# A change to a kernel

A Trainium2 kernel in Tile. Each change is traced through the code before it is run; then its result is given, and at the end why.

## The inputs

From the reference program:

~~~python
kernel_name = 'mk_recurrent_d1_jaxref_r8_0770d9'
_drawn_inputs = setup_inputs
def setup_inputs(seed: int=0):
    np.random.seed(seed)
    _w = jnp.asarray
    def _L0_attn_setup():
        import jax, jax.numpy as jnp
        import numpy as np
        K_FACTOR = 0.5
        key = jax.random.key(seed)
        k1, k2, k3, k4 = jax.random.split(key, 4)
        B, S, H, I = (1, 256, 512, 1376)
        x = jax.random.normal(k1, (B, S, H), dtype=jnp.float32)
        w_gate = jax.random.normal(k2, (I, H), dtype=jnp.float32) * 0.02
        w_up = jax.random.normal(k3, (I, H), dtype=jnp.float32) * 0.02
        w_down = jax.random.normal(k4, (H, I), dtype=jnp.float32) * 0.02
        return {'x': x, 'w_gate': w_gate, 'w_up': w_up, 'w_down': w_down}
    _L0_attn_in = _L0_attn_setup()
    def _L0_ffn_setup():
        import jax, jax.numpy as jnp
        import numpy as np
        DIM = 512
        INTER = 128
        E = 16
        GROUPS = 4
        LIM = 2
        K = 2
        SHARED_INTER = 2 * INTER
        SCALE = 1.0
        key = jax.random.key(seed)
        ks = jax.random.split(key, 16)
        def n(k, shape, s=0.02):
            return jax.random.normal(k, shape, jnp.float32) * s
        return {'x': jax.random.normal(ks[0], (1, 256, DIM), jnp.float32), 'router_w': n(ks[1], (DIM, E)), 'router_b': n(ks[2], (E,)), 'router_bias': n(ks[3], (E,), 1.0), 'ew1': n(ks[4], (E, DIM, INTER)), 'eb1': n(ks[5], (E, INTER)), 'ew2': n(ks[6], (E, DIM, INTER)), 'eb2': n(ks[7], (E, INTER)), 'ew3': n(ks[8], (E, INTER, DIM)), 'eb3': n(ks[9], (E, DIM)), 'sw1': n(ks[10], (DIM, SHARED_INTER)), 'sb1': n(ks[11], (SHARED_INTER,)), 'sw2': n(ks[12], (DIM, SHARED_INTER)), 'sb2': n(ks[13], (SHARED_INTER,)), 'sw3': n(ks[14], (SHARED_INTER, DIM)), 'sb3': n(ks[15], (DIM,))}
    _L0_ffn_in = _L0_ffn_setup()
    _d = {'L0_attn_x': _L0_attn_in['x'], 'L0_attn_w_gate': _L0_attn_in['w_gate'], 'L0_attn_w_up': _L0_attn_in['w_up'], 'L0_attn_w_down': _L0_attn_in['w_down'], 'L0_ffn_router_w': _L0_ffn_in['router_w'], 'L0_ffn_router_b': _L0_ffn_in['router_b'], 'L0_ffn_router_bias': _L0_ffn_in['router_bias'], 'L0_ffn_ew1': _L0_ffn_in['ew1'], 'L0_ffn_eb1': _L0_ffn_in['eb1'], 'L0_ffn_ew2': _L0_ffn_in['ew2'], 'L0_ffn_eb2': _L0_ffn_in['eb2'], 'L0_ffn_ew3': _L0_ffn_in['ew3'], 'L0_ffn_eb3': _L0_ffn_in['eb3'], 'L0_ffn_sw1': _L0_ffn_in['sw1'], 'L0_ffn_sb1': _L0_ffn_in['sb1'], 'L0_ffn_sw2': _L0_ffn_in['sw2'], 'L0_ffn_sb2': _L0_ffn_in['sb2'], 'L0_ffn_sw3': _L0_ffn_in['sw3'], 'L0_ffn_sb3': _L0_ffn_in['sb3']}
    _x0 = _d['L0_attn_x']
    _d['L0_attn_x'] = jax.random.normal(jax.random.fold_in(jax.random.key(seed), 1), (4, 256, 512), dtype=_x0.dtype)
    del _x0
    return _d
def setup_inputs(seed=0):
    import zlib
    import numpy as np
    out = dict(_drawn_inputs(seed))
    spreads = {}
    factors = {}
    for name, (base, spread) in spreads.items():
        noise = np.random.default_rng([zlib.crc32(name.encode()), seed]).standard_normal(out[name].shape)
        drawn = base * np.exp(spread * noise) if base else spread * noise
        out[name] = jnp.asarray(drawn.astype(out[name].dtype))
    for name, factor in factors.items():
        out[name] = (out[name] * factor).astype(out[name].dtype)
    return out
~~~

## The kernel

This version passes the check below. Parts that the changes do not touch are left out, as marked.

~~~python
from contextlib import ExitStack
import concourse.bass as bass
import concourse.tile as tile
from concourse import mybir
from concourse.bass import ts
from concourse.masks import make_identity
from concourse._compat import with_exitstack
F32 = mybir.dt.float32
F16 = mybir.dt.float16
BF16 = mybir.dt.bfloat16
I32 = mybir.dt.int32
AF = mybir.ActivationFunctionType
# ... lines 13 to 16 left out
P = 128
H = 512
HC = H // P
I = 1376
IC = (I + P - 1) // P
K_DROP = I // 2
N_TOK = 1024
HALF = 512
TPH = HALF // P
E = 16
NG = 4
EPG = E // NG
NCH = E + 2
EPS = 1e-5
NEG = -3.0e38
COLS = [(0, 512), (512, 512), (1024, I - 1024)]
AIM = K_DROP + 3.5
C0 = 0.78
DENS = 0.6135
NEAR = 3.6**2
GAINS = (1.0, 1.0, 0.5, 0.5, 0.5)
ROW_BUFS = 4
X_BUFS = 4
WA = 4 * N_TOK + 14 * P
SLOTS = 2
# ... lines 42 to 48 stand in the diff
    ctx: ExitStack,
    tc: tile.TileContext,
    x: bass.AP,
    wg: bass.AP,
    wu: bass.AP,
    wd: bass.AP,
    wexp: bass.AP,
    bcols: bass.AP,
    b3: bass.AP,
    rw: bass.AP,
    rb: bass.AP,
    rbias: bass.AP,
    out: bass.AP,
):
    nc = tc.nc
    const = ctx.enter_context(tc.tile_pool(name="const", bufs=1))
    big = ctx.enter_context(tc.tile_pool(name="big", bufs=1))
    rows = ctx.enter_context(tc.tile_pool(name="rows", bufs=1))
    work = ctx.enter_context(tc.tile_pool(name="work", bufs=2))
    small = ctx.enter_context(tc.tile_pool(name="small", bufs=2))
    route = ctx.enter_context(tc.tile_pool(name="route", bufs=1))
    dram = ctx.enter_context(tc.tile_pool(name="dram", bufs=2, space=DRAM))
    ps = ctx.enter_context(tc.tile_pool(name="ps", bufs=4, space=PSUM))
    ps_y = ctx.enter_context(tc.tile_pool(name="ps_y", bufs=4, space=PSUM))
    def psum(name):
        return ps.tile([P, 512], F32, tag="mm", name=name)
    NT = N_TOK // P
    x_sb = big.tile([P, NT, H], F32, tag="x", name="x_sb")
    for t in range(NT):
        nc.sync.dma_start(x_sb[:, t, :], x[ts(t, P), :])
    wg_sb = big.tile([P, HC, I], F32, tag="wg", name="wg_sb")
    for c in range(HC):
        nc.sync.dma_start(wg_sb[:, c, :], wg[ts(c, P), :])
    rw_sb = const.tile([P, HC, E], F32, tag="rw", name="rw_sb")
    nc.gpsimd.dma_start(rw_sb, rw)
    rb_sb = const.tile([P, E], F32, tag="rb", name="rb_sb")
    nc.gpsimd.dma_start(rb_sb, rb.partition_broadcast(P))
# ... lines 86 to 89 left out
    b3_sb = const.tile([E + 1, H], F32, tag="b3", name="b3_sb")
    nc.gpsimd.dma_start(b3_sb, b3)
    wu_sb = big.tile([P, HC, I], F32, tag="wu", name="wu_sb")
    wd_sb = big.tile([P, IC, H], F32, tag="wd", name="wd_sb")
    def load_down_weights():
        for c in range(HC):
            nc.gpsimd.dma_start(wu_sb[:, c, :], wu[ts(c, P), :])
# ... lines 97 to 111 left out
    xnT = big.tile([P, HC, N_TOK], F32, tag="xnT", name="xnT")
    mv = const.tile([P, NT, 2], F32, tag="mv", name="mv")
    rstd = const.tile([P, NT], F32, tag="rstd", name="rstd")
    def layernorm(half):
# ... lines 116 to 120 left out
        r = rstd[:, t0 : t0 + TPH]
# ... lines 122 to 125 left out
        nc.scalar.activation(sd, var, AF.Sqrt, bias=eps_sb)
# ... lines 127 to 131 left out
        nc.vector.tensor_scalar(q, q, -0.5, 1.5, ALU.mult, ALU.add)
# ... lines 133 to 165 left out
    def router(half):
# ... lines 167 to 178 left out
        lg = route.tile([P, TPH, E], F32, tag="lg", name=f"lg{half}")
# ... lines 180 to 218 left out
    def gate_proj(t):
        s = rows.tile([P, I], F32, tag="s", name=f"s{t}", bufs=5)
        a = rows.tile([P, I], F32, tag="a", name=f"a{t}", bufs=4)
        for lo, n in COLS:
            pz = psum(f"pz{t}_{lo}")
# ... lines 224 to 236 left out
    class Search:
        def __init__(self, tiles, on_act, name):
            self.tiles, self.on_act, self.name = tiles, on_act, name
            self.cand = small.tile([P, len(tiles)], I32, tag=f"cand{on_act}", name=f"cand{name}")
            nc.vector.memset(self.cand.bitcast(F32), 2.0)
            self.bit = 30
        def count(self, i, cnt, c):
            junk = work.tile([P, I], BF16, tag="junk_d", name=f"jd{self.name}_{i}", bufs=1)
            nc.vector.tensor_scalar(
                junk, self.tiles[i], c, None, ALU.is_lt, ALU.add, accum_out=cnt
            )
        def step(self):
# ... lines 249 to 253 left out
            cnt = small.tile([P, n], F32, tag=f"cnt{self.on_act}", name=f"cnt{self.name}_{b}")
            cf = self.cand.bitcast(F32)
            for i in range(n):
                if self.on_act:
                    junk = work.tile([P, I], BF16, tag="junk_a", name=f"ja{self.name}_{b}_{i}", bufs=1)
                    nc.scalar.activation(
# ... lines 260 to 262 left out
                        bias=cf[:, i : i + 1],
                        scale=-1.0,
                        accum_out=cnt[:, i : i + 1],
# ... lines 266 to 277 left out
        def finish(self):
# ... lines 279 to 281 left out
            if self.on_act:
                one = small.tile([P, n], I32, tag="one", name=f"one{self.name}")
# ... lines 284 to 286 left out
                cnt = small.tile([P, n], F32, tag="cntx", name=f"cntx{self.name}")
# ... lines 288 to 293 left out
    def drop_smallest(t, s, a, thr):
        junk = work.tile([P, I], BF16, tag="junk_d", name=f"jl{t}", bufs=1)
        below = small.tile([P, 1], F32, tag="below", name=f"below{t}")
        nc.vector.tensor_scalar(junk, a, thr, None, ALU.is_lt, ALU.add, accum_out=below)
# ... lines 298 to 399 left out
    S, A = {}, {}
# ... lines 401 to 443 left out
):
    nc = tc.nc
    NT = N_TOK // P
    NP = NT // 2
    const = ctx.enter_context(tc.tile_pool(name="const", bufs=1))
    big = ctx.enter_context(tc.tile_pool(name="big", bufs=1))
    rows = ctx.enter_context(tc.tile_pool(name="rows", bufs=1))
    work = ctx.enter_context(tc.tile_pool(name="work", bufs=2))
    small = ctx.enter_context(tc.tile_pool(name="small", bufs=2))
    route = ctx.enter_context(tc.tile_pool(name="route", bufs=1))
# ... lines 454 to 457 left out
    def load_x(t, again=""):
        xt = work.tile([P, H], F32, tag="x", name=f"x{again}{t}", bufs=X_BUFS)
        nc.sync.dma_start(xt, x[ts(t, P), :])
        return xt
    wg_sb = big.tile([P, HC * GW], F32, tag="wA", name="wg_sb").rearrange("p (c n) -> p c n", c=HC)
    wg_v = wg.rearrange("(c p) n -> p c n", p=P)
    GQ = GW // 4
    UQ = I // 4
    def load_wg(q):
        hi = min((q + 1) * GQ, I)
        nc.sync.dma_start(wg_sb[:, :, q * GQ : hi], wg_v[:, :, q * GQ : hi])
    X = {0: load_x(0)}
    load_wg(0)
    X[NP] = load_x(NP)
# ... lines 472 to 475 left out
    for t in (1, NP + 1):
        X[t] = load_x(t)
    zeros = work.tile([P, HALF], F32, tag="m", name="zeros")
# ... lines 479 to 484 left out
    nc.scalar.activation(zeros[:, :1], zeros[:, :1], AF.Silu)
    ident = const.tile([P, P], F32, tag="ident", name="ident")
    make_identity(nc, ident)
    rb_sb = const.tile([P, E], F32, tag="rb", name="rb_sb")
    nc.gpsimd.dma_start(rb_sb, rb.partition_broadcast(P))
# ... lines 490 to 495 left out
    def iota(n, step, base, mult, name):
        v = const.tile([P, n], F32, tag=name, name=name)
        nc.gpsimd.iota(
            v, [[step, n]], base=base, channel_multiplier=mult, allow_small_or_imprecise_dtypes=True
# ... lines 500 to 505 left out
    xs = big.tile([P, 7, 2, HALF], F32, tag="xs", name="xs")
    mv = const.tile([P, NP, 2, 2], F32, tag="mv", name="mv")
    rstd = const.tile([P, NP, 2], F32, tag="rstd", name="rstd")
    def stats(j, k):
        st = small.tile([P, 6], F32, tag="st", name=f"st{j}_{k}")
        nc.vector.bn_stats(st, X[j + NP * k])
        nc.vector.bn_aggr(mv[:, j, k, :], st)
    def scale(j, k, n):
        r = rstd[:, j, k : k + n]
        ve = small.tile([P, n], F32, tag="ve", name=f"ve{j}_{k}")
        nc.vector.tensor_single_scalar(ve, mv[:, j, k : k + n, 1], EPS, ALU.add)
        ri = r.bitcast(I32)
        nc.vector.tensor_single_scalar(ri, ve.bitcast(I32), 1, ALU.logical_shift_right)
        nc.vector.tensor_scalar(ri, ri, -1.0, float(0x5F3759DF), ALU.mult, ALU.add)
        q = small.tile([P, n], F32, tag="q", name=f"q{j}_{k}")
        for _ in range(3):
            nc.vector.tensor_mul(q, r, r)
            nc.vector.tensor_mul(q, q, ve)
            nc.vector.tensor_scalar(q, q, -0.5, 1.5, ALU.mult, ALU.add)
            nc.vector.tensor_mul(r, r, q)
    def centred(j, k, scaled=True):
        xn = work.tile([P, H], F32, tag="xn", name=f"xn{j + NP * k}")
        mean = mv[:, j, k, 0:1]
        if scaled:
            nc.vector.tensor_scalar(
                xn, X[j + NP * k], mean, rstd[:, j, k : k + 1], ALU.subtract, ALU.mult
            )
        else:
            nc.vector.tensor_scalar(xn, X[j + NP * k], mean, None, ALU.subtract)
        return xn
    def turn(j, k, xn):
        pt = psum(f"pt{j + NP * k}")
        for c in range(HC):
            nc.tensor.transpose(pt[:, ts(c, P)], xn[:, ts(c, P)], ident)
        nc.scalar.copy(
            xs[:, 2 * k : 2 * k + 2, :, ts(j, P)],
            pt.rearrange("p (b c n) -> p b c n", b=2, c=2),
        )
    def sums(j):
        def blk(b):
            return xs[:, b, :, ts(j, P)]
        nc.vector.tensor_add(blk(S1), blk(A21), blk(A22))
# ... lines 548 to 558 stand in the diff
            return psum(f"p{which}{self.name}")[:, : self.n]
        def copy(self, which):
            v = work.tile([P, HALF], F32, tag=which, name=f"{which}{self.name}")[:, : self.n]
            nc.scalar.copy(v, self.al)
            return v
        def m1(self):
            self.al = self.acc("al")
            self.mm(self.al, A11, "b11", True)
            self.m = self.copy("m")
        def m6(self):
            self.mm(self.al, S2, "t2", False)
            self.u = self.copy("u")
        def m7(self):
            self.be = self.acc("be")
            self.mm(self.be, S3, "b12", True)
        def m5(self):
            self.mm(self.al, S1, "t1", False)
            self.v = self.copy("v")
        def c22(self):
            self.out22()
        def m2(self):
            self.de = self.acc("de")
            self.mm(self.de, A12, "b21", True)
            self.out11()
        def m3(self):
            self.mm(self.al, S4, "b22", False)
            self.out12()
# ... lines 586 to 591 stand in the diff
        for i, (a, b) in enumerate(terms):
            nc.tensor.matmul(
                acc, a, b, start=first and i == 0, stop=i == len(terms) - 1,
                skip_group_check=not first,
            )
    def tsum(tag, n, name):
        return big.tile([P, GW], F32, tag=tag, name=name)[:, : 2 * n].rearrange(
            "p (c n) -> p c n", c=2
        )
    def blocks(w, n, names):
        d = {"b11": w[:, 0:2, :n], "b21": w[:, 2:4, :n], "b12": w[:, 0:2, n:], "b22": w[:, 2:4, n:]}
        for k in ("t1", "t2", "t4"):
            d[k] = tsum(k, n, f"{k}{names}")
        return d
    KEYS = ("b11", "b21", "b12", "b22", "t1", "t2", "t4")
    def sum_quarter(d, lo, n, eng):
        weight_sums(eng, *(d[k][:, :, lo : lo + n] for k in KEYS))
    lg = route.tile([P, NT, E], F32, tag="lg", name="lg")
    asum = const.tile([P, NT], F32, tag="asum", name="asum")
    S, A = {}, {}
    for j in range(NP):
        for k in range(2):
            S[j + NP * k] = rows.tile([P, GW], F32, tag=f"s{j}_{k}", name=f"s{j}_{k}")
    class Columns(Unit):
        def __init__(self, name, d, j, q, n, half):
            self.name, self.d, self.j, self.q, self.n = f"{name}{j}_{q}", d, j, q, n
            self.top, self.bot = S[j], S[j + NP]
            self.l, self.r = slice(q * n, (q + 1) * n), slice(half + q * n, half + (q + 1) * n)
        def mm(self, acc, blk, key, first):
            lo = self.q * self.n
            mul_acc(
                acc,
                [
                    (xs[:, blk, c, ts(self.j, P)], self.d[key][:, c, lo : lo + self.n])
# ... lines 626 to 629 left out
    class Gate(Columns):
        def out22(self):
            nc.vector.tensor_tensor(self.bot[:, self.r], self.be, self.v, ALU.add)
        def out11(self):
            nc.vector.tensor_tensor(self.top[:, self.l], self.de, self.m, ALU.add)
        def out12(self):
            hi = min(self.r.stop, I)
            n = hi - self.r.start
            nc.scalar.activation(self.top[:, self.r.start : hi], self.al[:, :n], AF.Silu)
            if hi == I:
                nc.vector.tensor_tensor(lg[:, self.j, :], self.al[:, n:], rb_sb, ALU.add)
        def out21(self):
            nc.vector.tensor_tensor(self.bot[:, self.l], self.be, self.u, ALU.add)
            if self.q:
                nc.vector.tensor_tensor(lg[:, self.j + NP, :], self.bot[:, I:], rb_sb, ALU.add)
        def done(self):
            if self.q:
                half = GW // 2
                nc.scalar.activation(self.top[:, :half], self.top[:, :half], AF.Silu)
                nc.scalar.activation(self.bot[:, :I], self.bot[:, :I], AF.Silu)
    def gate_plain(t, q):
        n, j, k = GQ, t % NP, t // NP
        pz = psum(f"pz{t}_{q}")[:, :n]
        mul_acc(
            pz,
            [
                (xs[:, 2 * k + c // 2, c % 2, ts(j, P)], wg_sb[:, c, q * n : (q + 1) * n])
                for c in range(HC)
            ],
            True,
        )
        hi = min((q + 1) * n, I)
# ... lines 662 to 674 stand in the diff
            t = j + NP * k
            A[t] = rows.tile([P, I], F32, tag="row", name=f"a{t}", bufs=ROW_BUFS)
            nc.scalar.activation(
                A[t], S[t][:, :I], AF.Abs, accum_out=asum[:, 2 * j + k : 2 * j + k + 1]
            )
            yield
    def search(j):
        n, t0 = 2, 2 * j
        a = [A[j], A[j + NP]]
        def col(name, m=n):
# ... lines 685 to 724 stand in the diff
            )
            yield
            nc.vector.max(v[:, i, :], w)
            yield
        nc.vector.tensor_scalar(cnt, cnt, 0.5, I / 2, ALU.mult, ALU.add)
        def b8(ap):
            return ap.unsqueeze(2).to_broadcast([P, n, 8])
        hit = small.tile([P, n, 8], F32, tag="hit", name=f"hit{j}")
        nc.vector.tensor_tensor(
            hit, iota8.unsqueeze(1).to_broadcast([P, n, 8]), b8(cnt), ALU.is_equal
        )
        nc.vector.tensor_mul(hit, hit, v)
        thr = col("thr")
        nc.vector.tensor_reduce(thr, hit, AX.X, ALU.add)
        nc.vector.tensor_tensor(hit, v, b8(thr), ALU.is_gt)
        over = col("over")
        nc.vector.tensor_reduce(over, hit, AX.X, ALU.add)
        nc.vector.scalar_tensor_tensor(over, over, float(K_DROP), cnt, ALU.add, ALU.is_equal)
        nc.vector.scalar_tensor_tensor(over, thr, 0.0, over, ALU.is_gt, ALU.mult)
        nc.vector.tensor_scalar(bad[:, t0 : t0 + n], over, -1.0, 1.0, ALU.mult, ALU.add)
        yield
        for i in range(n):
            s = S[j + NP * i][:, :I]
            nc.vector.scalar_tensor_tensor(
                s, a[i], thr[:, i : i + 1], s, ALU.is_gt, ALU.mult
            )
            yield
    def bc(ap, n):
        return ap.unsqueeze(2).to_broadcast([P, NT, n])
    def top2(v, n, tag):
        w = order[:, E - n :].unsqueeze(1).to_broadcast([P, NT, n])
        marks = []
        for step in range(2):
            m = route.tile([P, NT], F32, tag="tm", name=f"tm{tag}{step}")
            nc.vector.tensor_reduce(m, v, AX.X, ALU.max)
            yield
            pr = route.tile([P, NT, n], F32, tag=f"pr{n}", name=f"pr{tag}{step}")
            nc.vector.tensor_tensor(pr, v, bc(m, n), ALU.is_equal)
            nc.vector.tensor_tensor(pr, pr, w, ALU.mult)
            f = route.tile([P, NT], F32, tag="tf", name=f"tf{tag}{step}")
            nc.vector.tensor_reduce(f, pr, AX.X, ALU.max)
            oh = route.tile([P, NT, n], F32, tag=f"oh{n}_{step}", name=f"oh{tag}{step}")
            nc.vector.tensor_tensor(oh, pr, bc(f, n), ALU.is_equal)
            marks.append(oh)
            yield
            if step == 0:
                v2 = route.tile([P, NT, n], F32, tag="lg" if n == E else f"v2{n}", name=f"v2{tag}")
                nc.vector.scalar_tensor_tensor(v2, oh, NEG, v, ALU.mult, ALU.add)
                v = v2
        both = route.tile([P, NT, n], F32, tag=f"both{n}", name=f"both{tag}")
        nc.vector.tensor_add(both, marks[0], marks[1])
        return both
    def scores():
        mx = route.tile([P, NT], F32, tag="mx", name="mx")
        nc.vector.tensor_reduce(mx, lg, AX.X, ALU.max)
        nc.vector.tensor_tensor(lg, lg, bc(mx, E), ALU.subtract)
        sc = route.tile([P, NT, E], F32, tag="sc", name="sc")
        nc.scalar.activation(sc, lg, AF.Exp)
        yield
        yield
        sm = route.tile([P, NT], F32, tag="sm", name="sm")
        nc.vector.tensor_reduce(sm, sc, AX.X, ALU.add)
        nc.vector.reciprocal(sm, sm)
        nc.vector.tensor_tensor(sc, sc, bc(sm, E), ALU.mult)
        nc.vector.tensor_tensor(
            sc, sc, rbias_sb.unsqueeze(1).to_broadcast([P, NT, E]), ALU.add
        )
        return sc
    slots, mix, routed_w = [], [], []
# ... lines 794 to 799 left out
    def routing():
        sc = yield from scores()
        yield
        gm = route.tile([P, NT, NG], F32, tag="gm", name="gm")
        nc.vector.tensor_reduce(
            gm, sc.rearrange("p t (g e) -> p t g e", g=NG), AX.X, ALU.max
        )
        keep = yield from top2(gm, NG, "g")
        nc.vector.tensor_scalar(keep, keep, -1.0, -NEG, ALU.add, ALU.mult)
        mk = route.tile([P, NT, E], F32, tag="mk", name="mk")
        nc.vector.tensor_tensor(
            mk.rearrange("p t (g e) -> p (t g) e", g=NG),
            sc.rearrange("p t (g e) -> p (t g) e", g=NG),
            keep.rearrange("p t g -> p (t g)").unsqueeze(2).to_broadcast([P, NT * NG, EPG]),
            ALU.add,
        )
        yield
        both = yield from top2(mk, E, "e")
        for _ in range(3):
            yield
        pc = psum("pc")
        nc.tensor.matmul(
            pc[:, : NT * E], ones, both.rearrange("p t e -> p (t e)"), start=True, stop=True
        )
        yield
        yield
        use = route.tile([P, E], F32, tag="use", name="use")
        nc.vector.tensor_reduce(
            use, pc[:, : NT * E].rearrange("p (t e) -> p e t", t=NT), AX.X, ALU.add
        )
        nc.vector.scalar_tensor_tensor(use, use, 0.0, order, ALU.is_gt, ALU.mult)
        first = route.tile([P, 8], F32, tag="first", name="first")
        nc.vector.max(first, use)
        nc.vector.tensor_single_scalar(
            bad[:, NT : NT + 1], first[:, SLOTS : SLOTS + 1], 0.0, ALU.is_gt
        )
        back = route.tile([P, SLOTS], F32, tag="back", name="back")
        nc.vector.tensor_single_scalar(back, first[:, :SLOTS], -3.0 * P, ALU.mult)
# ... lines 838 to 841 left out
        nc.vector.tensor_scalar(
            grow, first[:, :SLOTS], -1.0, expid[:, 0:1], ALU.mult, ALU.add
        )
        for j in range(SLOTS):
            w = w12(f"r{j}")
            for k in range(2):
                fetch(w[:, ts(k, H)], w_rows, wrow[:, j, k : k + 1])
            routed_w.append(w)
        for j in range(SLOTS):
            b3r = work.tile([P, H], F32, tag="xn", name=f"b3r{j}")
            fetch(b3r, b3, grow[:, j : j + 1])
            b = route.tile([P, 2], F32, tag=f"bs{j}", name=f"bs{j}")
            gs = route.tile([P, NT], F32, tag=f"gs{j}", name=f"gs{j}")
            slots.append((wrow[:, j, 2:3], b))
            mix.append((gs, b3r))
        yield
        gates = both
        nc.vector.tensor_mul(gates, both, sc)
        for j in range(SLOTS):
            mark = route.tile([P, E], F32, tag="mark", name=f"mark{j}")
            nc.vector.tensor_scalar(mark, use, first[:, j : j + 1], None, ALU.is_equal)
            for k in range(2):
                tmp = route.tile([P, E], F32, tag="btmp", name=f"btmp{j}{k}")
                nc.vector.scalar_tensor_tensor(
                    tmp, bcols_sb[:, k * NCH : k * NCH + E], 1.0, mark, ALU.mult, ALU.mult,
                    accum_out=slots[j][1][:, k : k + 1],
                )
            pick = route.tile([P, NT, E], F32, tag="mk", name=f"pick{j}")
            nc.vector.tensor_tensor(
                pick, gates, mark.unsqueeze(1).to_broadcast([P, NT, E]), ALU.mult
            )
            nc.vector.tensor_reduce(mix[j][0], pick, AX.X, ALU.add)
            yield
    class Up(Columns):
        def times(self, s, acc, part):
            nc.vector.tensor_tensor(part, acc, part, ALU.add)
            nc.gpsimd.tensor_tensor(s, s, part, ALU.mult)
        def out22(self):
            self.times(self.bot[:, self.r], self.be, self.v)
        def out11(self):
            self.times(self.top[:, self.l], self.de, self.m)
        def out12(self):
            s = self.top[:, self.r]
            nc.vector.tensor_mul(s, s, self.al)
        def out21(self):
            self.times(self.bot[:, self.l], self.be, self.u)
    class Expert(Unit):
        n = HALF
        def __init__(self, name, w, b1, b2, i):
            self.name, self.b1, self.b2, self.i = name, b1, b2, i
            at = {"b12": 0, "b22": 1, "b11": 2, "b21": 3, "t1": 4, "t2": 5, "t4": 6}
            self.d = {
                k: w[:, 2 * P * i : 2 * P * (i + 1)].rearrange("p (c n) -> p c n", c=2)
                for k, i in at.items()
            }
        def prepare(self):
            weight_sums(nc.vector, *(self.d[k] for k in KEYS))
        def mm(self, acc, blk, key, first):
            mul_acc(acc, [(self.d[key][:, c, :], xs[:, blk, c, :]) for c in range(2)], first)
# ... lines 901 to 911 stand in the diff
            nc.vector.tensor_mul(self.hb, self.hb, self.u)
    def experts_out(t, g, ex):
        def down_expert(name, which):
# ... lines 915 to 924 stand in the diff
        for j, (gs, b3r) in enumerate(mix):
            py = down_expert(f"r{j}", ex[2 + j : 3 + j])
            nc.vector.scalar_tensor_tensor(g, py, gs[:, t : t + 1], g, ALU.mult, ALU.add)
            yield
        nc.scalar.activation(g, g, AF.Silu)
    def turn_product(t, sT):
        s = S[t]
        for c0 in range(0, IC, 4):
            n = min(4, IC - c0)
            pt = psum(f"ps{t}_{c0}")
            for c in range(c0, c0 + n):
                w = min(P, I - c * P)
                nc.tensor.transpose(pt[:w, ts(c - c0, P)], s[:, c * P : c * P + w], ident)
# ... lines 938 to 942 left out
            if full < n:
                w = I - (c0 + full) * P
                nc.scalar.copy(sT[:w, c0 + full, :], pt[:w, ts(full, P)])
    def finish(t, g, sT, xt, pieces=1):
        for k in range(pieces):
            cols = ts(k, H // pieces)
            po = psum(f"po{t}_{k}")[:, : H // pieces]
            terms = []
            for c in range(IC):
                w = min(P, I - c * P)
                terms.append((sT[:w, c, :], wd_sb[:w, c, cols]))
            mul_acc(po, terms, True)
            nc.vector.tensor_mul(g[:, cols], po, g[:, cols])
            add = nc.gpsimd if pieces == 1 else nc.vector
# ... lines 957 to 981 stand in the diff
    warm(256)
    scale(0, 0, 1)
    gate_plain(0, 0)
    stats(0, 1)
# ... lines 986 to 995 stand in the diff
    for i in range(2):
        nc.sync.dma_start(shared_w[i][:, : 2 * H], wexp[E + i, :, : 2 * H])
    wu_sb = big.tile([P, IC * H], F32, tag="wB", name="wu_sb")[:, : HC * I].rearrange(
        "p (c n) -> p c n", c=HC
# ... lines 1000 to 1026 stand in the diff
        b1, b2 = bcols_sb[:, e : e + 1], bcols_sb[:, NCH + e : NCH + e + 1]
        shared.append(Expert(f"s{i}", shared_w[i], b1, b2, i))
    routed, hid, w3, b3s, du = [], [], [], [], {}
    def make_routed(i):
        b = slots[i][1]
        routed.append(Expert(f"r{i}", routed_w[i], b[:, 0:1], b[:, 1:2], 2 + i))
        routed[i].prepare()
    def gate(j, q):
        return 0.35, lambda: Gate("g", dg, j, q, GQ, GW // 2)
    def up(j, q):
# ... lines 1037 to 1043 stand in the diff
    plan += [up(j, q) for j in range(2, NP) for q in range(2)]
    end = PERIOD * len(plan)
# ... lines 1046 to 1062 stand in the diff
        moe = big.tile([P, HC * GW], F32, tag="wA", name="moe")
        hid.extend(moe[:, ts(i, N_TOK)] for i in range(4))
        for i in range(2):
            w3.append(moe[:, 4 * N_TOK + i * H : 4 * N_TOK + (i + 1) * H])
            nc.sync.dma_start(w3[i], wexp[E + i, :, 2 * H :])
        du.update(blocks(wu_sb, I // 2, "u"))
# ... lines 1069 to 1076 stand in the diff
    def fetch_w3():
        w = w12("w3")
        for i in range(SLOTS):
            w3.append(w[:, ts(i, H)])
            fetch(w3[2 + i], w_rows, slots[i][0])
        b3s.append(w[:, 2 * H : 3 * H])
        nc.sync.dma_start(b3s[0], b3[E].partition_broadcast(P))
    at(r_at + 13, fetch_w3)
    tiles = [j + NP * k for j in range(NP) for k in range(2)]
# ... lines 1086 to 1100 stand in the diff
            share, make = plan[slot // PERIOD]
            lines[slot] = make()
        for begun, unit in list(lines.items()):
            for part, k in AT.items():
                if begun + k == slot:
# ... lines 1106 to 1116 stand in the diff
        nc.sync.dma_start(
            wd_sb[:, c0:c1, :], wd[c0 * P : c1 * P, :].rearrange("(c p) h -> p c h", p=P)
        )
    nc.sync.dma_start(wd_sb[: I - full * P, full, :], wd[full * P :, :])
    flat = big.tile([P, 7, 2, HALF], F32, tag="xs", name="sT").rearrange("p b c n -> p (b c n)")
    sT = [
        flat[:, i * IC * P : (i + 1) * IC * P].rearrange("p (c n) -> p c n", c=IC)
        for i in range(5)
# ... lines 1125 to 1131 stand in the diff
            turn_product(tiles[i + 1], sT[(i + 1) % len(sT)])
        if i + 3 < NT:
            again[tiles[i + 3]] = load_x(tiles[i + 3], "r")
        finish(t, y[t], sT[i % len(sT)], again[t], pieces=2 if i == NT - 1 else 1)
# ... lines 1136 to 1141 stand in the diff
            nc.vector.tensor_reduce(worst, bad, AX.X, ALU.add)
            pf = psum("pf")
            nc.tensor.matmul(pf[:1, :1], worst, ones[:, 0:1], start=True, stop=True)
            nc.vector.tensor_single_scalar(flag[:1, :], pf[:1, :1], 0.0, ALU.is_gt)
def swiglu_topk_gated_by_moe_kernel(
    tc: tile.TileContext,
    x: bass.AP,
    wg: bass.AP,
    wu: bass.AP,
    wd: bass.AP,
    wexp: bass.AP,
    bcols: bass.AP,
    b3: bass.AP,
    rw: bass.AP,
    rb: bass.AP,
    rbias: bass.AP,
    out: bass.AP,
):
    nc = tc.nc
    args = (x, wg, wu, wd, wexp, bcols, b3, rw, rb, rbias, out)
    with ExitStack() as keep:
        pool = keep.enter_context(tc.tile_pool(name="flag", bufs=1))
# ... lines 1164 to 1168 left out
def _layout(inputs):
    import numpy as np
    a = {k: np.asarray(v) for k, v in inputs.items()}
    def experts(routed, shared):
        sh = shared.reshape(H, 2, P).transpose(1, 0, 2)
        w = np.concatenate([routed, sh], 0)
        return w.reshape(NCH, HC, P, P).transpose(0, 2, 1, 3).reshape(NCH, P, H)
    w3 = np.concatenate([a["L0_ffn_ew3"], a["L0_ffn_sw3"].reshape(2, P, H)], 0)
    wexp = np.concatenate(
        [
            experts(a["L0_ffn_ew1"], a["L0_ffn_sw1"]),
            experts(a["L0_ffn_ew2"], a["L0_ffn_sw2"]),
            w3,
# ... lines 1182 to 1193 left out
    arrays = {
        "x": a["L0_attn_x"].reshape(N_TOK, H),
# ... lines 1196 to 1206 left out
def kernel(**inputs):
    import concourse.bacc as _bacc
    import concourse.tile as _tile
    from concourse import mybir as _mybir
    from concourse.bass_utils import run_bass_kernel_spmd as _run
    nc = _bacc.Bacc("TRN2", target_bir_lowering=False, num_devices=1)
    arrays, args = {}, []
    for name, a in _layout(inputs).items():
        arrays[f"in_{name}_dram"] = a
        args.append(
            nc.dram_tensor(f"in_{name}_dram", a.shape, _mybir.dt.from_np(a.dtype), kind="ExternalInput").ap()
        )
    args.append(nc.dram_tensor("out_0_dram", (N_TOK, H), F32, kind="ExternalOutput").ap())
# ... lines 1220 to 1223 left out
~~~

## The check

Each version is built for the chip and then run in the instruction-level simulator with its race detector on. The run must end, and the outputs must be finite and agree with the reference within bounds. A version can fail by a data race, a semaphore race, a deadlock, NaN or inf, wrong values, a read of memory that it has not written, or a refusal by the build. The simulator fills memory that was never written with NaN and refuses most reads of bytes that still belong to an earlier tile. Tile gives a tile its slot at its first write; tiles of one tag take their slots in the order in which the code first writes them, while other ready work may be reordered; a deadlock over slots is found when the kernel is built. The race detector takes semaphore waits and drains, with what follows from them, as order. Queue order serves between TensorE's matmuls and transposes, except in the row-tile case below; on another engine it does not order a compute instruction's write after an earlier compute instruction's read, whatever the distance. It also counts as data races, when nothing orders them, two engines on one PSUM bank and 32-partition quadrant, reads included; two matmuls from different row tiles of one tiling mode into one bank and quadrant; and two Pool instructions in which different Q7 cores both read or both write the same 16 partitions, the cores being counted from each operand's start partition. A wait on an engine's compute instruction covers its earlier compute instructions. Most reads of SBUF or PSUM bytes last written under another tensor's name are refused, padding included.

## Change 1, to the kernel above

~~~diff
--- before.py
+++ after.py
@@ -42,7 +42,7 @@
 GW = I + E
 A11, A12, A21, A22, S1, S2, S4 = range(7)
 S3 = A21
-AT = {"m1": 0, "m6": 3, "m7": 4, "m5": 6, "c22": 7, "m2": 8, "m3": 9, "m4": 12, "done": 13}
+AT = {"m1": 0, "m6": 3, "m7": 4, "m5": 6, "c22": 7, "m2": 8, "m3": 9, "more": 11, "m4": 12, "done": 13}
 PERIOD = 7
 @with_exitstack
 def general_path(
@@ -548,11 +548,9 @@
         nc.vector.tensor_sub(blk(S2), blk(S1), blk(A11))
         nc.vector.tensor_sub(blk(S3), blk(A11), blk(A21))
         nc.vector.tensor_sub(blk(S4), blk(A12), blk(S2))
-    def weight_sums(eng, b11, b21, b12, b22, t1, t2, t4):
-        eng.tensor_sub(t1, b12, b11)
-        eng.tensor_sub(t2, b22, t1)
-        eng.tensor_sub(t4, b21, t2)
-        eng.tensor_sub(b12, b22, b12)
+    def weight_sums(eng, b11, b21, b12, b22, t1, t2, t4, since=0, upto=4):
+        for v, a, b in ((t1, b12, b11), (t2, b22, t1), (t4, b21, t2), (b12, b22, b12))[since:upto]:
+            eng.tensor_sub(v, a, b)
     class Unit:
         wide = HALF
         def acc(self, which):
@@ -586,6 +584,8 @@
         def m4(self):
             self.mm(self.be, A22, "t4", False)
             self.out21()
+        def more(self):
+            pass
         def done(self):
             pass
     def mul_acc(acc, terms, first):
@@ -662,13 +662,14 @@
         w = hi - q * n
         r = rstd[:, 0, 0:1] if t == 0 else 1.0
         nc.scalar.activation(S[t][:, q * n : hi], pz[:, :w], AF.Silu, scale=r)
-        if hi == I:
-            if t == 0:
-                nc.vector.scalar_tensor_tensor(
-                    lg[:, t, :], pz[:, w:], r, rb_sb, ALU.mult, ALU.add
-                )
-            else:
-                nc.vector.tensor_tensor(lg[:, t, :], pz[:, w:], rb_sb, ALU.add)
+        return pz[:, w:]
+    def logits(t, z):
+        if t == 0:
+            nc.vector.scalar_tensor_tensor(
+                lg[:, t, :], z, rstd[:, 0, 0:1], rb_sb, ALU.mult, ALU.add
+            )
+        else:
+            nc.vector.tensor_tensor(lg[:, t, :], z, rb_sb, ALU.add)
     bad = const.tile([P, NT + 1], F32, tag="bad", name="bad")
     def absolute(j):
         for k in range(2):
@@ -685,40 +686,36 @@
             return small.tile([P, m], F32, tag=name, name=f"{name}{j}")
         total = asum[:, t0 : t0 + n]
         c = col("c")
-        nc.vector.tensor_single_scalar(c, total, C0 / I, ALU.mult)
+        nc.gpsimd.tensor_single_scalar(c, total, C0 / I, ALU.mult)
         slope = small.tile([P, len(GAINS), n], F32, tag="slope", name=f"slope{j}")
         for k, gain in enumerate(GAINS):
-            nc.vector.tensor_single_scalar(
+            nc.gpsimd.tensor_single_scalar(
                 slope[:, k, :], total, -gain / (DENS * I * I), ALU.mult
             )
         yield
         d, m = col("d"), col("m_")
+        def count(i, to, name):
+            junk = work.tile([P, I], BF16, tag="junk", name=f"{name}{j}_{i}", bufs=1)
+            nc.scalar.activation(
+                junk, a[i], AF.Sign, bias=c[:, i : i + 1], scale=-1.0, accum_out=to[:, i : i + 1]
+            )
         for k in range(len(GAINS)):
-            junk = work.tile([P, I], BF16, tag="junk", name=f"ja{j}_{k}", bufs=1)
-            nc.scalar.activation(
-                junk, a[0], AF.Sign, bias=c[:, 0:1], scale=-1.0, accum_out=d[:, 0:1]
-            )
-            junk = rows.tile([P, I], F32, tag="w", name=f"jd{j}_{k}")
-            nc.vector.tensor_scalar(
-                junk, a[1], c[:, 1:2], None, ALU.is_lt, ALU.add, accum_out=d[:, 1:2]
-            )
+            for i in range(n):
+                count(i, d, f"j{k}_")
+                yield
             yield
-            yield
-            nc.vector.tensor_scalar(d[:, 0:1], d[:, 0:1], 0.5, I / 2 - AIM, ALU.mult, ALU.add)
-            nc.vector.tensor_single_scalar(d[:, 1:2], d[:, 1:2], -AIM, ALU.add)
-            nc.vector.tensor_mul(m, d, d)
-            nc.vector.scalar_tensor_tensor(m, m, NEAR, slope[:, k, :], ALU.is_gt, ALU.mult)
-            nc.vector.tensor_mul(d, d, m)
-            nc.vector.tensor_add(c, c, d)
+            nc.gpsimd.tensor_scalar(d, d, 0.5, I / 2 - AIM, ALU.mult, ALU.add)
+            nc.gpsimd.tensor_mul(m, d, d)
+            nc.gpsimd.tensor_scalar(m, m, -NEAR, 0.0, ALU.add, ALU.max)
+            nc.gpsimd.tensor_single_scalar(m, m, 1.0, ALU.min)
+            nc.gpsimd.tensor_mul(m, m, slope[:, k, :])
+            nc.gpsimd.tensor_mul(d, d, m)
+            nc.gpsimd.tensor_add(c, c, d)
             yield
         cnt = col("cnt")
         v = small.tile([P, n, 8], F32, tag="v", name=f"v8{j}")
         for i in range(n):
-            junk = work.tile([P, I], BF16, tag="junk", name=f"jc{j}_{i}", bufs=1)
-            nc.scalar.activation(
-                junk, a[i], AF.Sign, bias=c[:, i : i + 1], scale=-1.0,
-                accum_out=cnt[:, i : i + 1],
-            )
+            count(i, cnt, "jc")
             w = rows.tile([P, I], F32, tag="w", name=f"w{j}_{i}")
             nc.vector.scalar_tensor_tensor(
                 w, a[i], c[:, i : i + 1], a[i], ALU.is_lt, ALU.mult
@@ -901,11 +898,12 @@
         def out22(self):
             self.ht, self.hb = hid[self.i][:, :HALF], hid[self.i][:, HALF:]
             nc.vector.tensor_tensor(self.v, self.be, self.v, ALU.add)
-            nc.scalar.activation(self.hb, self.v, AF.Silu, bias=self.b1)
         def out11(self):
             nc.vector.scalar_tensor_tensor(self.m, self.de, self.b2, self.m, ALU.add, ALU.add)
         def out12(self):
             nc.scalar.activation(self.ht, self.al, AF.Silu, bias=self.b1)
+            nc.scalar.activation(self.hb, self.v, AF.Silu, bias=self.b1)
+        def more(self):
             nc.vector.tensor_mul(self.ht, self.ht, self.m)
         def out21(self):
             nc.vector.scalar_tensor_tensor(self.u, self.be, self.b2, self.u, ALU.add, ALU.add)
@@ -915,10 +913,6 @@
             py = psum(f"py{name}{t}")
             mul_acc(py, [(h[:, ts(t, P)], w) for w, h in which], True)
             return py
-        acc = b3s[0]
-        for gs, b3r in mix:
-            nc.vector.scalar_tensor_tensor(g, b3r, gs[:, t : t + 1], acc, ALU.mult, ALU.add)
-            acc = g
         py = down_expert("s", ex[:2])
         nc.vector.tensor_add(g, g, py)
         yield
@@ -957,25 +951,28 @@
             add.tensor_tensor(g[:, cols], g[:, cols], xt[:, cols], ALU.add)
             nc.sync.dma_start(out[ts(t, P), cols], g[:, cols])
     class Filler:
-        def __init__(self):
-            self.jobs, self.credit = [], 0.0
+        def __init__(self, *lanes):
+            self.lanes, self.credit = [list(v) for v in lanes], 0.0
         def one(self):
-            while self.jobs:
-                try:
-                    next(self.jobs[0])
-                    return
-                except StopIteration:
-                    self.jobs.pop(0)
+            for lane in self.lanes:
+                while lane:
+                    try:
+                        next(lane[0])
+                        self.lanes.remove(lane)
+                        self.lanes.append(lane)
+                        return True
+                    except StopIteration:
+                        lane.pop(0)
+            return False
         def draw(self, share):
             self.credit += share
             while self.credit >= 1:
                 self.credit -= 1
                 self.one()
         def rest(self):
-            while self.jobs:
-                self.one()
+            while self.one():
+                pass
     V, G = nc.vector, nc.gpsimd
-    filler = Filler()
     dg = blocks(wg_sb, GW // 2, "g")
     stats(0, 0)
     turn(0, 0, centred(0, 0, scaled=False))
@@ -986,10 +983,20 @@
     scale(0, 1, 1)
     x4n = centred(0, 1)
     gate_plain(0, 2)
+    gate_plain(0, 1)
     turn(0, 1, x4n)
     x0n = centred(0, 0)
-    X[2] = load_x(2)
-    X[NP + 2] = load_x(NP + 2)
+    for t in (2, NP + 2):
+        X[t] = load_x(t)
+    q0 = [dg[k][:, :, :GQ] for k in KEYS]
+    weight_sums(V, *q0, upto=3)
+    gate_plain(NP, 0)
+    gate_plain(NP, 2)
+    turn(0, 0, x0n)
+    stats(1, 0)
+    stats(1, 1)
+    scale(1, 0, 2)
+    x1n, x5n = centred(1, 0), centred(1, 1)
     def w12(name):
         return big.tile([P, 7 * 2 * P], F32, tag="w12", name=f"w12_{name}", bufs=2)
     shared_w = [w12("s0"), w12("s1")]
@@ -1000,27 +1007,21 @@
     )
     for c in range(HC):
         nc.sync.dma_start(wu_sb[:, c, :], wu[ts(c, P), :])
-    gate_plain(NP, 0)
-    q0 = [dg[k][:, :, :GQ] for k in KEYS]
-    q1 = [dg[k][:, :, GQ:] for k in KEYS]
-    gate_plain(0, 1)
-    gate_plain(NP, 2)
-    weight_sums(V, *q0)
-    gate_plain(0, 3)
-    turn(0, 0, x0n)
-    stats(1, 0)
-    stats(1, 1)
-    scale(1, 0, 2)
-    xa, xb = centred(1, 0), centred(1, 1)
-    gate_plain(NP, 1)
-    turn(1, 0, xa)
-    turn(1, 1, xb)
-    gate_plain(NP, 3)
-    weight_sums(G, *q1)
-    sums(1)
-    sums(0)
     for t in (3, NP + 3):
         X[t] = load_x(t)
+    gate_plain(NP, 1)
+    turn(1, 0, x1n)
+    turn(1, 1, x5n)
+    weight_sums(V, *q0, since=3)
+    z0 = gate_plain(0, 3)
+    stats(2, 0)
+    stats(2, 1)
+    sums(1)
+    z4 = gate_plain(NP, 3)
+    scale(2, 0, 2)
+    weight_sums(G, *(dg[k][:, :, GQ:] for k in KEYS))
+    logits(0, z0)
+    x2n = {k: centred(2, k) for k in range(2)}
     shared = []
     for i in range(2):
         e = E + i
@@ -1037,7 +1038,7 @@
         return 0.9, lambda: Up("u", du, j, q, UQ, I // 2)
     plan = [gate(j, q) for j in range(1, NP) for q in range(2)]
     g_end = PERIOD * len(plan)
-    plan += [(1.0, lambda: shared[0]), (1.0, lambda: shared[1])]
+    plan += [(0.6, lambda: shared[0]), (0.6, lambda: shared[1])]
     plan += [up(j, q) for j in range(2) for q in range(2)]
     r_at = PERIOD * len(plan)
     plan += [(1.0, lambda: routed[0]), (1.0, lambda: routed[1])]
@@ -1046,17 +1047,19 @@
     hooks = {}
     def at(slot, fn, *args):
         hooks.setdefault(slot, []).append((fn, args))
-    def bring(j, slot):
-        got = {}
-        at(slot, stats, j, 0)
-        at(slot + 1, stats, j, 1)
-        at(slot + 2, scale, j, 0, 2)
-        for k in range(2):
-            at(slot + 4 + k, lambda k=k: got.update({k: centred(j, k)}))
-            at(slot + 6 + k, lambda k=k: turn(j, k, got[k]))
-        at(slot + 8, sums, j)
-    bring(2, 2)
-    bring(3, 16)
+    at(1, logits, NP, z4)
+    at(4, turn, 2, 0, x2n[0])
+    at(5, turn, 2, 1, x2n[1])
+    at(8, sums, 2)
+    x3n = {}
+    at(3, stats, 3, 0)
+    at(4, stats, 3, 1)
+    at(6, scale, 3, 0, 2)
+    for k in range(2):
+        at(10 + k, lambda k=k: x3n.update({k: centred(3, k)}))
+        at(15 + k, lambda k=k: turn(3, k, x3n[k]))
+    at(18, sums, 3)
+    at(24, sums, 0)
     at(g_end - 4, shared[0].prepare)
     at(g_end + 2, shared[1].prepare)
     def after_gate():
@@ -1069,8 +1072,8 @@
         for q in range(2):
             sum_quarter(du, q * UQ, UQ, G)
     at(g_end + 6, after_gate)
-    way = Filler()
-    at(g_end + 6, way.jobs.append, routing())
+    way = Filler([])
+    at(g_end + 6, way.lanes[0].append, routing())
     at(r_at - 5, way.rest)
     at(r_at - 4, make_routed, 0)
     at(r_at + 2, make_routed, 1)
@@ -1086,15 +1089,30 @@
     place, y, again = [], {}, {}
     ahead = 4
     def begin_y():
+        w = w12("y")
+        place.extend(w[:, ts(i, H)] for i in range(3))
+    def more_y():
         for k in ("t1", "t2", "t4"):
-            w = big.tile([P, GW], F32, tag=k, name=f"{k}y")
-            place.extend([w[:, :H], w[:, GW // 2 : GW // 2 + H]])
+            place.append(big.tile([P, GW], F32, tag=k, name=f"{k}y")[:, :H])
+    def experts_base(i):
+        t = tiles[i]
+        y[t] = place[i % 6]
+        acc = b3s[0]
+        for gs, b3r in mix:
+            nc.vector.scalar_tensor_tensor(
+                y[t], b3r, gs[:, t : t + 1], acc, ALU.mult, ALU.add
+            )
+            acc = y[t]
     def experts(i):
-        t = tiles[i]
-        y[t] = place[i % len(place)]
-        yield from experts_out(t, y[t], list(zip(w3, hid)))
+        yield from experts_out(tiles[i], y[tiles[i]], list(zip(w3, hid)))
+    at(r_at + 20, begin_y)
+    for i in range(3):
+        at(end - 14 + 4 * i, experts_base, i)
     at(end - 20, lambda: [again.update({t: load_x(t, "r")}) for t in tiles[:3]])
-    filler.jobs += [absolute(0), search(0), absolute(1), search(1), absolute(2), absolute(3)]
+    def search_job(j):
+        yield from absolute(j)
+        yield from search(j)
+    filler = Filler([search_job(0), search_job(2)], [search_job(1), search_job(3)])
     lines = {}
     for slot in range(end + AT["done"] - PERIOD + 1):
         if slot % PERIOD == 0 and slot < end:
@@ -1106,11 +1124,9 @@
                     getattr(unit, part)()
         for fn, args in hooks.get(slot, []):
             fn(*args)
-        if slot == r_at + PERIOD:
-            filler.jobs += [search(2), search(3)]
         way.one()
         filler.draw(share)
-    begin_y()
+    more_y()
     wd_sb = big.tile([P, IC * H], F32, tag="wB", name="wd_sb").rearrange("p (c n) -> p c n", c=IC)
     full = I // P
     for c0, c1 in ((0, 4), (4, 8), (8, full)):
@@ -1125,7 +1141,9 @@
     ]
     for i in range(ahead):
         for _ in experts(i):
-            filler.one()
+            filler.draw(0.3)
+        if i + 3 < NT:
+            experts_base(i + 3)
     turn_product(tiles[0], sT[0])
     for i, t in enumerate(tiles):
         if i + 1 < NT:
@@ -1136,6 +1154,8 @@
         if i + ahead < NT:
             for _ in experts(i + ahead):
                 filler.draw(2)
+            if i + ahead + 3 < NT:
+                experts_base(i + ahead + 3)
         if i == NT - 3:
             filler.rest()
             worst = small.tile([P, 1], F32, tag="worst", name="worst")
~~~

### Trace

1. Hunks in order.
- `AT` gains `"more": 11`; `Unit.more` is a no-op, and Expert overrides it.
- `weight_sums` becomes a sliced list of four subtractions.
- `gate_plain` returns `pz[:, w:]` (PSUM), and `logits` reads it later.
- `search` moves small arithmetic to GpSimd and all counts to ScalarE through `junk`.
- Expert's second Silu moves to `out12`, and the multiply by `self.m` moves to `more`.
- `experts_out` loses its base sum; `experts_base` takes it over.
- `Filler` gets lanes and rotates them.
- The prologue is reordered: `x`, `xn`, `xs`, `dg`, `wg_sb`.
- The hooks for j = 2, 3 and `sums(0)` are re-timed.
- `y` uses one `w12` tile plus t1/t2/t4, giving six places.
- `filler` starts with two lanes of search jobs.

2. `weight_sums`: q0 runs the first three subtractions, then `since=3` rewrites b12 in place, which is wg_sb columns 696 to 1043. Those are plain quarter q=2, whose readers `gate_plain(0, 2)` and `gate_plain(NP, 2)` both come earlier in the code. The q1 sums rewrite columns 1044 to 1391 after both q=3 products. Program order therefore gives the weights their right values, and Tile adds the waits.

3. `gate_plain` for q=3: GQ=348, hi=1376, w=332, so `pz[:, 332:]` is 16 wide, matching E. For other q, w=348 and the returned slice is empty and unused; how the builder takes an empty slice is not shown. z4 is held until slot 1, with few PSUM allocations in between, so its bank is released by a line that comes soon.

4. Prologue, token tile 0. The first `turn(0, 0, centred(0, 0, scaled=False))` writes unscaled data, and `gate_plain` applies `r = rstd[:, 0, 0:1] if t == 0`. Does every `gate_plain(0, ...)` precede `turn(0, 0, x0n)`, which writes scaled data into the same `xs` blocks? Quarters 0, 2 and 1 do. `z0 = gate_plain(0, 3)` now comes after it. Columns 1044 to 1375 and the logits of tile 0 are therefore scaled by rstd twice. With normal inputs rstd is within a few percent of 1, so the effect on the output is small, but the values are not the intended ones.

5. Tags `x` (4 bufs) and `xn` (2 bufs). x2 takes X[4]'s slot after `x4n`; X[3] takes X[1]'s after `x1n`. The xn order is c00, x4n, x0n, x1n, x5n, x2n; each third writer follows the `turn` that frees its slot. No slot cycle shows here.

6. GpSimd operands in `search`: c, d, m, slope and asum are SBUF tiles, all starting at partition 0, so each core keeps to its own 16 partitions. The Trainium skill's PSUM page bars GpSimd from PSUM, and none of these is PSUM. The step is `max(0, m-NEAR)` clipped to 1, a softened form of the old comparison. Legal.

7. `Filler` lanes against the plan. `one()` advances the first lane holding a job, then `self.lanes.remove(lane)` and `self.lanes.append(lane)`, so calls alternate between lanes. The lanes are `[search_job(0), search_job(2)]` and `[search_job(1), search_job(3)]`. `gate` returns share 0.35. Credit by slot: 0.35, 0.70, 1.05 at slot 2 (lane 0: `absolute(0)`, first row), then 0.05, 0.40, 0.75, 1.10 at slot 5. The second call reaches lane 1, that is `absolute(1)` with k=0 and t=1: `A[t], S[t][:, :I], AF.Abs`.

8. Has S[1] been written by slot 5? The plan starts with `gate(1, 0)` at slot 0 and `gate(1, 1)` at slot 7. By slot 5 Gate 1_0 has run m1 (0), m6 (3) and m7 (4); none of these touches S. Its writes are `out22` at 7 (bottom, S[5]), `out11` at 8 (top left, S[1]), `out12` at 9 and `out21` at 12. Gate 1_1 writes S[1] at 15 and 16, and `done` applies Silu at 20. `gate_plain` writes only S[0] and S[NP]. No printed line writes S[1] before this read.

9. Could Tile's ordering rescue it? Dependencies follow program order, so a read traced before the writes is not made to wait for them; the later writes become writes after a read. Tile `s1_0` is first written later still, so at the read it has no contents under its own name. In the old code `filler.jobs` held `absolute(1)` behind all of `search(0)`, past g_end=42; the alternation removes that delay. At slot 8 (credit 2.10 + 1.05 = 3.15 in total) lane 0 does S[NP], and around slot 11 lane 1 reads S[5], whose q1 half is written at 14 and 19. That is a second unwritten read.

10. `w12`: s0, s1, r0, r1, w3, y share two slots. With r_at=84 and end=126, y is created at 104, after routed[1]'s `m4` at 103, and first written at 112. `mix` and `b3s` exist by slot 97. This ordering closes.

11. `place` has six entries, and `y[t] = place[i % 6]`. The loop over `range(ahead)` calls `experts_base(3)` to `experts_base(6)`. `experts_base(6)` overwrites place[0], while `finish(tiles[0], ...)` reads y[0] only afterwards. Base 7 likewise overwrites place[1] before finish(1). Tile orders these accesses, so there is no race; tiles 0, 1, 6 and 7 take wrong values. Later, experts(6) adds onto tile 0's finished output.

12. Expert: `out12` runs at 9, `more` at 11 and `m4` at 12; `self.v` is still held in tag `v` until the second Silu. It closes as printed.

13. Ranking. The Abs read of S[1] at slot 5 is met first and holds on every schedule, because no writer precedes it. The overwritten `y` places and the doubled rstd would give wrong values further on, and NaN could follow from the same unwritten read. The forecast is a refused read of never-written memory.

Verdict before the run: it reads memory that it has not written, or goes out of bounds (chance of passing: 4 in 100).

### Result

The version deadlocked.

~~~text
DeadlockException: Deadlock detected!
Tile w12_w3_1154 (needed by I-1161, InstDMACopy from kernel.py::1086) is waiting for a slot of tag 'w12' of pool 'big' (bufs=2); all of that tag's slots are held by w12_r0_870, w12_r1_877.
Tile w1_0_1046 (needed by I-1047, InstTensorScalarPtr from kernel.py::720) is waiting for a slot of tag 'w' of pool 'rows' (bufs=1); all of that tag's slots are held by w0_0_1036.
If the tiles on a line above must be live at the same time, raise bufs= for their tag or give some of them another tag.
  line 1240, in kernel: with _tile.TileContext(nc) as tc:
~~~

## Trying a fix

Line one: `w12_w3` lacks a slot, held by r0 and r1. Line two: `w1_0` waits for the sole slot of `w`, held by `w0_0`. The rotating lanes trace the write of w0_0, `yield`, the write of w1_0, and only then `nc.vector.max` on w0_0; likely the blocked write holds VectorE's later work, routed units included. Write and max need one uninterrupted step; fresh space is not needed. The lanes also outrun other data: step 8's Abs reads S[1] before slot 20, where Gate 1_1 is done. Steps 4 and 11 hold too: tile 0's last quarter is scaled twice, and six places serve seven live y. The repair joins write and max, starts lane 1 at slot 20, scales once and gives nine places.

~~~diff
--- before.py
+++ after.py
@@ -661,14 +661,9 @@
         hi = min((q + 1) * n, I)
         w = hi - q * n
-        r = rstd[:, 0, 0:1] if t == 0 else 1.0
+        r = rstd[:, 0, 0:1] if t == 0 and q < 3 else 1.0
         nc.scalar.activation(S[t][:, q * n : hi], pz[:, :w], AF.Silu, scale=r)
         return pz[:, w:]
     def logits(t, z):
-        if t == 0:
-            nc.vector.scalar_tensor_tensor(
-                lg[:, t, :], z, rstd[:, 0, 0:1], rb_sb, ALU.mult, ALU.add
-            )
-        else:
-            nc.vector.tensor_tensor(lg[:, t, :], z, rb_sb, ALU.add)
+        nc.vector.tensor_tensor(lg[:, t, :], z, rb_sb, ALU.add)
     bad = const.tile([P, NT + 1], F32, tag="bad", name="bad")
     def absolute(j):
@@ -721,5 +716,4 @@
                 w, a[i], c[:, i : i + 1], a[i], ALU.is_lt, ALU.mult
             )
-            yield
             nc.vector.max(v[:, i, :], w)
             yield
@@ -1094,8 +1088,9 @@
     def more_y():
         for k in ("t1", "t2", "t4"):
-            place.append(big.tile([P, GW], F32, tag=k, name=f"{k}y")[:, :H])
+            w = big.tile([P, GW], F32, tag=k, name=f"{k}y")
+            place.extend([w[:, :H], w[:, GW // 2 : GW // 2 + H]])
     def experts_base(i):
         t = tiles[i]
-        y[t] = place[i % 6]
+        y[t] = place[i]
         acc = b3s[0]
         for gs, b3r in mix:
@@ -1113,5 +1108,6 @@
         yield from absolute(j)
         yield from search(j)
-    filler = Filler([search_job(0), search_job(2)], [search_job(1), search_job(3)])
+    filler = Filler([search_job(0), search_job(2)], [])
+    at(20, filler.lanes[1].extend, [search_job(1), search_job(3)])
     lines = {}
     for slot in range(end + AT["done"] - PERIOD + 1):
~~~

Each `w` is now read before another lane can write its successor, so one slot suffices. Each search job takes 28 calls. By count, job 2 ends near call 105, before `turn_product` of tile 2 near call 115, and `absolute(3)` comes before Up 3 writes S[3] at slot 119. Nine places cover eight tiles without more space. Left-out lines, PSUM slots and the changed Pool arithmetic remain risks, yet the counts leave room. Chance of passing: 77 in 100.

The patched version passed the check.

The run confirms that the patched version builds and passes; it was not run on a chip. The patch removes the deadlock, but no hunk was tested alone. By count, starting lane 1 at slot 20 puts it about seven calls behind lane 0, which alone would also keep one lane's write of `w` out of the other's gap between write and `max`. The run therefore does not single out the joined step. It gives up a lane switch between write and `max` and lane 1's start before slot 20. A second `w` buffer was another place, its space uncounted. "S[3] at slot 119" is wrong: Up 3_0 writes S[7] then, S[3] at 120.

## Why change 1 failed

The deciding rule, from the code and the message, is that a tag with one slot cannot serve a second tile until the first one's last read, and here that read stood later in the code on the same engine, whose order `manual_schedule` fixes. The `w12` line is likely a consequence: `fetch_w3` at slot 97 needs `r0`'s slot. Before change 1 the same `yield` was safe because `Filler` ran `jobs[0]` to its end first.

On a chip. The build stops while the instructions are being ordered, so no program exists and nothing reaches a chip.

The trace in hindsight. No step visited tag `w`. Step 7 established that "calls alternate between lanes" but applied it only to `absolute`; carried on to the `yield` between the write of `w` and `nc.vector.max`, it shows the second lane's write ahead of the first lane's read. Step 10 treats `w12` only by slots, which holds without a stall. Step 13's "met first" is false: a slot deadlock stops the build before any read is simulated.

The findings of steps 4, 8, 9 and 11 stand in the code, but no run showed any of them. The "tiles 0, 1, 6 and 7" of step 11 are positions in `tiles`, that is tiles 0, 4, 3 and 7. The patched version has none of the three faults: lane 1 starts at slot 20, after the unit parts of that slot; tile 0's last quarter is scaled once; and each of the eight tiles has its own place.

To carry over. When generators that ran one after another are interleaved, compare the slots of every tag they share with the tiles they can hold at once. With a single slot, any `yield` between a tile's write and its last read lets the other generator request the slot first; where `manual_schedule` fixes the engine's order and that read then stands behind the blocked write on the same engine, neither can go on.
